# A change to a kernel

A Trainium2 kernel in raw Bass. Each change is traced through the code before it is run; then its result is given, and at the end why.

## The inputs

From the reference program:

~~~python
kernel_name = 'mk_cond_seq_d2_seqx_r8_4e9589'
~~~

The reference program's inputs, by name, type and shape:

~~~text
x: float32 [16, 128, 144]
cond_1152: float32 [16, 144]
L0_cond_w_adaln: float32 [144, 864]
L0_cond_b_adaln: float32 [864]
L0_cond_w_qkv: float32 [144, 432]
L0_cond_b_qkv: float32 [432]
L0_cond_w_proj: float32 [144, 144]
L0_cond_b_proj: float32 [144]
L0_cond_w_gate: float32 [144, 4]
L0_cond_w1: float32 [4, 144, 576]
L0_cond_b1: float32 [4, 576]
L0_cond_w2: float32 [4, 576, 144]
L0_cond_b2: float32 [4, 144]
L1_cond_ln1_w: float32 [144]
L1_cond_ln1_b: float32 [144]
L1_cond_wq: float32 [144, 144]
L1_cond_wk: float32 [144, 144]
L1_cond_wv: float32 [144, 144]
L1_cond_wo: float32 [144, 144]
L1_cond_wo_b: float32 [144]
L1_cond_ln2_w: float32 [144]
L1_cond_ln2_b: float32 [144]
L1_cond_fc1_w: float32 [144, 576]
L1_cond_fc1_b: float32 [576]
L1_cond_fc2_w: float32 [576, 144]
L1_cond_fc2_b: float32 [144]
L1_cond_ada_w: float32 [144, 864]
L1_cond_ada_b: float32 [864]
~~~

## The kernel

This version passes the check below. Parts that the changes do not touch are left out, as marked.

~~~python
from contextlib import ExitStack
import concourse.bass as bass
from concourse import mybir
ALU = mybir.AluOpType
ACT = mybir.ActivationFunctionType
AX = mybir.AxisListType
F32 = mybir.dt.float32
F32R = mybir.dt.float32r
BF16 = mybir.dt.bfloat16
P = 128
BATCH, SEQ, C = 16, 128, 144
HEADS, HD = 16, 9
EXPERTS, HID = 4, 576
SCALE = HD ** -0.5
EPS = (1e-6, 1e-5)
CM = P
CR = C - CM
SLOT = 32
NS = P // SLOT
G = 4
NG = BATCH // G
GT = G * SEQ
PAIRS = 2
HP = HEADS // PAIRS
HB = HP // 2
LEAD = 4
RING = 5
NP = PAIRS * BATCH
GP = PAIRS * G
OW = HD + 1
PARTS = 3
SROWS = PARTS * PARTS * HD
MROWS = SROWS + 2
CT = HD * HEADS
ROWS8 = 8 * HEADS
VW = 32
MT0 = EXPERTS * HID // P
MT1 = 5
MSET = (0, 1, 3, 4)
def build(nc, x, cond, w_adaln, b_adaln, w_qkv, b_qkv, w_proj, b_proj, w_gate, w1, b1, w2, b2,
          ln1_w, ln1_b, wq, wk, wv, wo, wo_b, ln2_w, ln2_b, fc1_w, fc1_b, fc2_w, fc2_b,
          ada_w, ada_b, out):
    qk_dram = nc.dram_tensor("qk_scratch", [2 * NG, 2, G, PARTS, CT, SEQ], BF16).ap()
    gate_dram = nc.dram_tensor("gate_scratch", [2, 2, BATCH, C], F32).ap()
    with ExitStack() as ctx:
        def sb(name, shape, dt=F32):
            return ctx.enter_context(nc.sbuf_tensor(name, shape, dt))
        def sem(name):
            return ctx.enter_context(nc.semaphore(name))
        s_pair = ctx.enter_context(nc.psum_tensor("s_pair", [P, 1024], F32))
        st_pair = ctx.enter_context(nc.psum_tensor("st_pair", [P, 1024], F32))
        bank = [s_pair[:, 0:512], s_pair[:, 512:1024], st_pair[:, 0:512], st_pair[:, 512:1024]]
        bank += [ctx.enter_context(nc.psum_tensor(f"bank{i}", [P, 512], F32))[:, :] for i in range(4, 8)]
        O_BANK, PREP, SMALL = (4, 5), bank[6], bank[7]
        REST_BANK = {0: bank[3], 1: bank[1], 3 * NG + 1: bank[1], 3 * NG + 2: bank[1], 3 * NG + 3: bank[1]}
        HALF = 3 * C
        MOD_BANK = (bank[0][:, 0:P], PREP[:, 0:P])
        MODT_BANK = ((bank[1], bank[4]), (bank[2], SMALL))
        QK_BANK = ((PREP, bank[1], bank[2]), (PREP, bank[4], bank[5]), (PREP,) * 3, (PREP,) * 3,
                   (PREP, bank[1], bank[2]), (PREP, bank[2], bank[3]), (PREP,) * 3, (PREP,) * 3)
        V_BANK = ((bank[3], SMALL),) + ((PREP, PREP),) * 3 + ((PREP, bank[3]),) + ((PREP, PREP),) * 3
        DOWN_BANK = bank[4], bank[5], SMALL
# ... lines 63 to 90 left out
        mod_sb = sb("mod_sb", [BATCH, 2, HALF])
        c_tmp = mod_sb[:, 0, :]
        g_att = sb("g_att", [P, G, C])
        g_mlp = sb("g_mlp", [P, G, C])
        sq = [sb(f"sq{l}", [P, 3 * C]) for l in range(2)]
        sqr = [sb(f"sqr{l}", [P, 3 * C]) for l in range(2)]
        bw = sb("bw", [P, EXPERTS, C])
        wqk_hi = [sb(f"wqk_hi{l}", [P, 2 * C], F32R) for l in range(2)]
        wqk_lo = [sb(f"wqk_lo{l}", [P, 2 * C], F32R) for l in range(2)]
        wqk_r = [sb(f"wqk_r{l}", [P, 2 * C], F32R) for l in range(2)]
        wv_r = [sb(f"wv_r{l}", [P, C], F32R) for l in range(2)]
        wo_m = [sb(f"wo_m{l}", [P, C]) for l in range(2)]
        wo_r = [sb(f"wo_r{l}", [P, C]) for l in range(2)]
        N0, N1 = EXPERTS * HID, HID
        w1_hi = sb("w1_hi", [P, N0], F32R)
        w1_lo = sb("w1_lo", [P, N0], F32R)
        w1_r = sb("w1_r", [P, N0], F32R)
        f1_hi = sb("f1_hi", [P, N1], F32R)
        f1_lo = sb("f1_lo", [P, N1], F32R)
        f1_r = sb("f1_r", [P, N1], F32R)
        sg = sb("sg", [P, SLOT])
        sgr = sb("sgr", [P, SLOT])
        w2_sb = sb("w2_sb", [P, EXPERTS * MT1, C])
        f2_sb = sb("f2_sb", [P, MT1, C])
        b2_sb = sb("b2_sb", [P, EXPERTS, C])
        hid = sb("hid", [P, MT0 * GT])
        hid4 = sb("hid4", [P, GT])
        NA = 6 * C
        ada_m = [hid[:, (2 * l) * NA:(2 * l + 1) * NA] for l in range(2)]
        ada_r = [hid[0:CR + 1, (2 * l + 1) * NA:(2 * l + 2) * NA] for l in range(2)]
        o = 4 * NA
        s1 = hid[:, o:o + N0]
        s1r = hid[:, o + N0:o + 2 * N0]
        o += 2 * N0
        sf = hid[:, o:o + N1]
        sfr = hid[:, o + N1:o + 2 * N1]
        parts = sb("parts", [P, 3, G, PARTS, SEQ], BF16)
        resid = sb("resid", [P, GT])
        QA = sb("QA", [P, G, HEADS, SEQ], BF16)
        KA = sb("KA", [P, G, HEADS, SEQ], BF16)
        HQ = HEADS * SEQ // 2
        fifth = [hid[:, i * HQ:(i + 1) * HQ].bitcast(BF16).rearrange("p (h t) -> p h t", h=HEADS)
                 for i in range(2)]
        QAs = [QA[:, j, :, :] for j in range(G)] + [fifth[0]]
        KAs = [KA[:, j, :, :] for j in range(G)] + [fifth[1]]
        V = sb("V", [P, 2 * G, HEADS, OW])
        mx = sb("mx", [P, HEADS])
        mp_pad = sb("mp_pad", [P, P], BF16)
        mp = mp_pad[:, 0:2 * HEADS].rearrange("p (s h) -> p s h", s=2)
        mT = sb("mT", [2 * HEADS, SEQ], BF16)
        pr = sb("pr", [P, 2, HP * SEQ])
        neg_one = pr[0:2, 0, 0:SEQ // 2].bitcast(BF16)
        osb = sb("osb", [P, 512])
        wp32, wr32 = resid[:, 0:2 * C], osb[:, 0:2 * C]
        first_resid = (resid, osb, pr[:, 1, 0:GT])
        later_resid = (resid, hid[:, 2 * HQ:2 * HQ + GT], hid[:, 2 * HQ + GT:2 * HQ + 2 * GT])
        rinv = sb("rinv", [P, HEADS])
        an = sb("an", [P, 2 * P])
        aT = sb("aT", [P, 2 * SEQ])
        tmp = sb("tmp", [P, C])
        lgT = sb("lgT", [P, SEQ])
        lg = sb("lg", [P, G, EXPERTS])
        lmax = sb("lmax", [P, G])
        beat = sb("beat", [P, EXPERTS, G, EXPERTS])
        cnt = sb("cnt", [P, G, EXPERTS])
        sel = sb("sel", [P, G, EXPERTS])
        dl = sb("dl", [P, G, EXPERTS])
        ex = sb("ex", [P, G, EXPERTS])
        es = sb("es", [P, G, EXPERTS])
        den = sb("den", [P, G])
        rden = sb("rden", [P, G])
        cw = sb("cw", [P, G, EXPERTS])
        bw2 = sb("bw2", [P, 2, C])
        bias4 = pr[:, 0, 0:G * C].rearrange("p (j c) -> p j c", j=G)
        acc = aT[:, 0:C]
        names = """rest_zero ld_x0 ld_x ld_c ld_ada0 ld_ada1 ld_ln ld_qkv0 ld_qkv1 ld_wo ld_s1 ld_w1 ld_f1 ld_w2
            zeroed pooled neg_st silu cond_T cond_c mod_mm mod_T mod_done gate_c gate_st wsplit qk_weights split_s
            stats_s sums_s vars_s aggr_s rstd_s normed T_done h_main h_hi h_lo h_rest r_hi h_ready
            v_weights qk_mm part_a part_r part_b part_c scr_w scr_rest v_mm v_ready m_first
            padded s_mm max_s msplit mt_mm mt_c m_ld st_mm exp_s pv_mm o_ev o_T rinv_s an_s a_T a_c
            proj_mm att_t x_att g_att_ld0 g_att_ld1 g_mlp_ld gate_x cw_b mix_s mod_read
            gl_mm gl_c lg_T gate_s gate_e cw_s b2_s w1_mm gelu w2_mm acc_s acc_g x_mlp
            f1_mm f1_gelu f2_mm f2_t st_out""".split()
        s = {n: sem(n) for n in names}
        qk_ld = [sem(f"qk_ld{j}") for j in range(RING)]
        half_ld = [sem(f"half_ld{h}") for h in range(PAIRS)]
        def need(eng, name, value):
            if isinstance(value, int) and value <= 0:
                return
            eng.wait_ge(s[name], value)
        def xt(t):
            return xs[:, t * C:(t + 1) * C]
        def prep_order(L, p):
            a0 = NG * L
            pre, first, mid, late, post = [], [], [], [], []
            for i in range(1, G + 2):
                n, a = place(2 * L + i // NG, i % NG), a0 + i
                if i < NG:
                    r = p - GP * i
                    early, joint = L == 0 and i == 1, L == 1 and i == 1
                    q = 0 if i == 1 else r
                    if i > 2 or L == 1:
                        if r == (-23 if i > 2 else -19):
                            first.append(("STATS", n))
                        if r == (-22 if i > 2 else -18):
                            first.append(("MOMENTS", n))
                        if r == (-20 if i > 2 else -17):
                            first.append(("APPLY", (n, (0, 1))))
                        if r == -16:
                            first.append(("APPLY", (n, (2, 3))))
                    if -11 <= q <= -9:
                        pre.append(("PART_R", (a, q + 11)))
                        mid.append(("PART_B", (a, q + 11)))
                        late.append(("STORE", (a, q + 11)))
                        if q > -11:
                            late.append(("STORE_R", (a, q + 11)))
                    if joint and p == -4:
                        late += [("QK", (a, 0)), ("QK", (a, 1))]
                    if joint and p == -3:
                        late.append(("QK", (a, 2)))
                        first += [("PART_R", (a, 0)), ("PART_R", (a, 1))]
                        mid += [("PART_B", (a, 0)), ("PART_B", (a, 1))]
                        late += [("STORE", (a, 0)), ("STORE", (a, 1)), ("STORE_R", (a, 1))]
                    if joint and p == -2:
                        first.append(("PART_R", (a, 2)))
                        mid.append(("PART_B", (a, 2)))
                        late += [("STORE", (a, 2)), ("STORE_R", (a, 2))]
                    if joint and p in (-2, -1):
                        late.append(("V", (a, p + 2)))
                    if early and p == -4:
                        for t in (1, 2):
                            late += [("QK", (a, t)), ("PART_R", (a, t))]
                    if early and p == -3:
                        late += [("PART_B", (a, t)) for t in range(PARTS)]
                    if early and p < -2:
                        late.append(("V", (a, p + 4)))
                    if early and p == -3:
                        first.append(("STATS", 2))
                    if early and p == -2:
                        first.append(("MOMENTS", 2))
                        late += [("LOAD", 3)] + [("STORE", (a, t)) for t in range(PARTS)]
                    if early and p in (-1, 0):
                        first.append(("APPLY", (2, (2 * p + 2, 2 * p + 3))))
                    if early and p == 0:
                        late += [("STORE_R", (a, 1)), ("STORE_R", (a, 2))]
                    if r == -15:
                        late.append(("H_MAIN", n))
                    if r == -14:
                        post.append(("H_REST", n))
                    if r == -13:
                        late.append(("H_SPLIT", n))
                    if -12 <= q <= -10:
                        late.append(("QK", (a, q + 12)))
                    if q in (-9, -8):
                        late.append(("V", (a, q + 9)))
                    if joint and p in (-1, 0):
                        late.append(("LOAD_Q" if p < 0 else "LOAD_K", G * a))
                    elif r in (-8 if i == 1 else -7, -6, -4, -2):
                        late.append(("LOAD", G * a + (r + 8) // 2))
                    if r == -1:
                        late.append(("G_ATT", (a, 0)))
                    if r == 3:
                        late.append(("G_ATT", (a, 1)))
                else:
                    r = p - 20 - (i - NG) * 7
                    if r == 0:
                        first.append(("STATS", n))
                    if r == 1:
                        first.append(("MOMENTS", n))
                    if r in (2, 3):
                        first.append(("APPLY", (n, (0, 1) if r == 2 else (2, 3))))
                    if i == NG and r == 4:
                        post.append(("H_MAIN", n))
                    if i == NG and r in (5, 7):
                        late.append(("H_REST" if r == 5 else "H_SPLIT", n))
            if p == (0 if L == 0 else -2):
                late += [("G_ATT", (a0, 0)), ("G_ATT", (a0, 1))]
            if L == 0:
                if p == 2:
                    late.append(("GATES", 1))
                if 23 <= p < 31:
                    late.append(("LATE", 4))
                if 9 <= p < 19:
                    mid.append(("ROUND_W", p - 9))
                if 11 <= p < 21:
                    late.append(("SPLIT_W", p - 11))
            if p == NP - 2:
                late.append(("G_MLP", NG * L))
            if p in (NP - 3, NP - 1):
                late.append(("UP_PE", (L, 0, (p - NP + 3) // 2)))
            return pre, first, mid, late, post
        def attention_step(L, p):
            B0, P0 = BATCH * L, NP * L
            b, h = p // PAIRS, p % PAIRS
            pre, first, mid, late, post = prep_order(L, p)
            yield from pre
            if L == 0 and p == 0:
                yield "KEEP_CLOCK", ("exp", 9)
            if p == 0:
                yield "SCORE", P0
            if h == 0 and 0 <= b + 1 < BATCH:
                yield "MAX_T", B0 + b + 1
            if L == 0 and p in (-2, 1):
                yield "KEEP_CLOCK", ("scores", 12 if p < 0 else 4)
            if p + LEAD < NP:
                yield "MAX", P0 + p + LEAD
            if p > 0:
                yield "SCORE", P0 + p
            yield from mid
            if h == 0 and 0 <= b - 2:
                yield "PROJ", B0 + b - 2
            if h == 1 and 0 <= b - 1:
                yield "OUT_T", B0 + b - 1
            yield from first
            yield from late
            if 0 <= p - 1:
                yield "PV", P0 + p - 1
            yield from post
            if h == 1 and 0 <= b - 1:
                yield "ATT_T", B0 + b - 1
        def attention_end(L):
            B1 = BATCH * (L + 1)
            yield "PV", NP * (L + 1) - 1
            yield "PROJ", B1 - 2
            yield "UP_PE", (L, 0, 2)
            yield "OUT_T", B1 - 1
            yield "GELU", (L, 0, 0)
            yield "UP_PE", (L, 0, 3)
            yield "ATT_T", B1 - 1
            yield "GELU", (L, 0, 1)
            yield "UP_PE", (L, 0, 4)
            yield "GELU", (L, 0, 2)
            yield "PROJ", B1 - 1
            yield "GELU", (L, 0, 3)
            yield "GELU", (L, 0, 4)
        UP_EARLY = 5
        def prologue(L):
            if L == 1:
                return
            yield "WEIGHTS_V", 0
            for t in range(PARTS):
                yield "QK", (0, t)
                yield "PART_R", (0, t)
            for t in range(PARTS):
                yield "PART_B", (0, t)
                yield "PART_C", (0, t)
                yield "STORE", (0, t)
            yield "GATES", 0
            yield "STATS", 1
            yield "MOMENTS", 1
            yield "APPLY", (1, (0, 1))
            yield "APPLY", (1, (2, 3))
            yield "MODT", (0, 1)
            yield "V", (0, 0)
            yield "V", (0, 1)
            yield "KEEP_CLOCK", ("norm", 20)
            yield "H_MAIN", 1
            yield "H_REST", 1
            yield "MOD", (1, 0)
            yield "SPLIT_M", 1
            yield "SPLIT_R", 1
            yield "MOD", (1, 1)
            yield "LOAD_H", 0
            yield "STORE_R", (0, 1)
            yield "STORE_R", (0, 2)
            yield "LOAD_H", 1
            yield "QK", (1, 0)
            yield "PART_R", (1, 0)
            yield "LOAD", 1
            yield "LOAD", 2
        def mlp_order(L, g):
            n = place(2 * L + 1, g)
            to_attention = L == 0 and g == NG - 1
            more, ahead = n + 1 < 4 * NG, n + 2 < 4 * NG
            a = NG
            if g > 0:
                yield "G_MLP", NG * L + g
            tiles = MT0 if L == 0 else MT1
            for m in range(tiles):
                if L == 0 and m == 4:
                    yield "LOGITS", g
                if not (g == 0 and m < UP_EARLY):
                    yield "UP", (L, g, m)
                if L == 0 and m == 6:
                    yield "LOGITS_T", g
                if L == 0 and g == 0 and m == 7:
                    yield "MODT", (1, 0)
                    yield "MODT", (1, 1)
                if L == 0 and m == 10:
                    yield "MIX", g
                if L == 0 and g == 1 and m == 11:
                    yield "WEIGHTS", 1
                if L == 0 and more and m == 10:
                    yield "H_MAIN", n + 1
                if L == 0 and more and m == 13:
                    yield "H_REST", n + 1
                if L == 1 and ahead and m == 2:
                    yield "STATS", n + 2
                    yield "MOMENTS", n + 2
                if L == 0 and g == 0 and m < 8:
                    yield "LATE", 2
                if L == 0 and g == NG - 2 and m in (7, 8):
                    yield ("STATS", "MOMENTS")[m - 7], n + 2
                if to_attention and m in (0, 2):
                    yield from (("LOAD", G * a + j) for j in (2 * (m // 2), 2 * (m // 2) + 1))
                if to_attention and m == 3:
                    yield "APPLY", (n + 1, (2, 3))
            if L == 0:
                yield "H_SPLIT", n + 1
            if L == 1 and more:
                yield "H_MAIN", n + 1
                yield "SPLIT_M", n + 1
                yield "H_REST", n + 1
            if L == 1:
                between = {0: [("APPLY", (n + 2, (0, 1)))] if ahead else [],
                           1: [("SPLIT_R", n + 1)] if more else [],
                           2: [("APPLY", (n + 2, (2, 3)))] if ahead else []}
            elif g < NG - 2:
                between = {0: [("STATS", n + 2)], 2: [("MOMENTS", n + 2)], 4: [("APPLY", (n + 2, (0, 1)))],
                           6: [("APPLY", (n + 2, (2, 3)))]}
            elif g == NG - 2:
                between = {0: [("QK", (a, t)) for t in range(3)]
                           + [("PART_R", (a, 0)), ("PART_B", (a, 0)), ("STORE", (a, 0))],
                           1: [("PART_R", (a, 1)), ("PART_B", (a, 1)), ("STORE", (a, 1)), ("STORE_R", (a, 1)),
                               ("PART_R", (a, 2)), ("PART_B", (a, 2)), ("STORE", (a, 2)), ("STORE_R", (a, 2)),
                               ("V", (a, 0)), ("V", (a, 1)), ("APPLY", (n + 2, (0, 1)))],
                           2: [("APPLY", (n + 2, (2, 3)))],
                           3: [("H_MAIN", n + 2)],
                           4: [("H_REST", n + 2)],
                           5: [("H_SPLIT", n + 2), ("STATS", n + 3)],
                           6: [("MOMENTS", n + 3)],
                           7: [("APPLY", (n + 3, (0, 1)))]}
            else:
                between = {i: attention_step(1, (i - 1) // 2 - LEAD) for i in (1, 3, 5, 7)}
            for i in range(G * (2 - L)):
                yield "DOWN", (L, g, i)
                yield from between.get(i, ())
            if L == 1:
                yield "OUT", g
        def program():
            for L in range(2):
                yield from prologue(L)
                for p in range(-LEAD if L == 0 else 0, NP):
                    yield from attention_step(L, p)
                yield from attention_end(L)
                for g in range(NG):
                    yield from mlp_order(L, g)
        def rows(t):
            return P if t > 0 else 2 * HEADS
        def by_batch(tile, n):
            return tile[0:n, :].rearrange("c (j t) -> c j t", j=G)
        def resid_of(a, t):
            return (first_resid if a % NG < 2 else later_resid)[t]
        def slot_of(B):
            return B % BATCH % RING
        def uses_of_slot(B):
            in_layer = (BATCH - 1 - slot_of(B)) // RING + 1
            return B // BATCH * in_layer + B % BATCH // RING + (0 if slot_of(B) == 0 else 1)
        def max_landed(B):
            if B % BATCH == 0:
                return "m_first", 16 * (B // BATCH + 1)
            return "m_ld", 16 * (B - B // BATCH)
        def last_in_slot(B):
            b = B % BATCH
            if b >= RING:
                return B - RING
            return -1 if B < BATCH else max(n for n in range(BATCH) if n % RING == b)
        def phase(n):
            if n in (2 * NG - 1, 2 * NG):
                return (2, 0) if n == 2 * NG - 1 else (1, NG - 1)
            return n // NG, n % NG
        def place(ph, g):
            n = NG * ph + g
            return 4 * NG - 1 - n if n in (2 * NG - 1, 2 * NG) else n
        def values_before(n):
            ph, g = phase(n)
            if ph % 2 == 0:
                return 2 * (NG * (ph // 2) + g)
            return 2 * NG * (ph // 2 + 1) + (2 if n == 2 * NG else 0)
        def need_inputs_used(eng, n):
            ph, g = phase(n - 1)
            need(eng, "v_mm", values_before(n))
            if n > 0 and ph % 2:
                need(eng, *(("w1_mm", MT0 * (g + 1)) if ph == 1 else ("f1_mm", MT1 * (g + 1))))
        def split_by_pool(n):
            ph, g = phase(n)
            return ph % 2 == 0 and g > 1
        def piece(k):
            return slice(k * HID, (k + 1) * HID)
        WPIECES = 10
        NADA = 16 * 3
        QK_LOADS = 16 * (1 + PARTS)
        NW2 = 16 * (2 * EXPERTS + 4)
        NLN = 16 * (4 + 4 * NS)
        NW1 = 16 * (2 + 2 * NS)
        NQKV = (16 * (1 + 2 * NS), 16 * (3 + 3 * NS))
        block = ctx.enter_context(nc.Block())
        @block.sync
        def _(sp):
            xv = x.rearrange("b p c -> p b c")
            xd = xs[:, :].rearrange("p (b c) -> p b c", c=C)
            sp.dma_start(c_nat[:, 0:C], cond).then_inc(s["ld_c"], 16)
            sp.dma_start(xd[:, 0:G], xv[:, 0:G]).then_inc(s["ld_x0"], 16)
            def load_ada(L, w, b):
                done = s[f"ld_ada{L}"]
                sp.dma_start(ada_m[L], w[0:CM, :]).then_inc(done, 16)
                sp.dma_start(ada_r[L][0:CR, :], w[CM:C, :]).then_inc(done, 16)
                sp.dma_start(ada_r[L][CR:CR + 1, :], b.unsqueeze(0)).then_inc(done, 16)
# ... lines 499 to 565 left out
            def store_parts(a, t):
                sp.wait_ge(s["part_c"], 3 * a + t + 1)
                if t > 0:
                    sp.dma_start(qk_dram[a, t - 1, 0, :, 0:ROWS8, :].rearrange("p c t -> c p t"),
                                 parts[0:ROWS8, t, 0, :, :]).then_inc(s["scr_w"], 16)
                    return
                for which in range(2):
                    sp.dma_start(qk_dram[a, which, :, :, ROWS8:CT, :].rearrange("j p c t -> c (j p) t"),
                                 parts[which * HEADS:(which + 1) * HEADS, t, :, :, :]
                                 .rearrange("c j p t -> c (j p) t")).then_inc(s["scr_w"], 16)
            def store_rest(a, t):
                sp.wait_ge(s["part_c"], 3 * a + t + 1)
                sp.dma_start(qk_dram[a, t - 1, 1:, :, 0:ROWS8, :].rearrange("j p c t -> c (j p) t"),
                             parts[0:ROWS8, t, 1:, :, :].rearrange("c j p t -> c (j p) t")
                             ).then_inc(s["scr_rest"], 16)
# ... lines 581 to 601 left out
            def load_k(B):
                a, j, k, rows3 = B // G, B % G, slot_of(B), PARTS * HD
                for p in range(PARTS):
                    r = p * rows3
                    sp.dma_start(KAs[k][r:r + rows3, :, :].rearrange("p h t -> p (h t)"),
                                 qk_dram[a, 1, j].rearrange("b (d h) t -> d b (h t)", h=HEADS)
                                 ).then_inc(qk_ld[k], 16)
# ... lines 609 to 620 left out
            def store_max(B):
                sp.wait_ge(s["mt_c"], B + 1)
                sp.dma_start(QAs[slot_of(B)][SROWS:MROWS, :, :], mT[:, :]).then_inc(s["m_ld"], 16)
            def load_gate_att(a, half):
                L, t = a // NG, G * (a % NG) + 2 * half
                need(sp, "x_att", G * (a - 1) + 2 * half + 2)
                if a % NG == 0 and half == 0:
                    sp.wait_ge(s["gate_st"], 16 * (L + 1))
                sp.dma_start(g_att[:, 2 * half:2 * half + 2, :],
                             gate_dram[L, 0, t:t + 2, :].partition_broadcast(P)).then_inc(s[f"g_att_ld{half}"], 16)
            def load_gate_mlp(m):
                L, t = m // NG, G * (m % NG)
                need(sp, "x_mlp", G * m)
                sp.dma_start(g_mlp[:, :, :],
                             gate_dram[L, 1, t:t + G, :].partition_broadcast(P)).then_inc(s["g_mlp_ld"], 16)
            def store_gates(L):
                sp.wait_ge(s["gate_c"], 2 * L + 2)
                sp.dma_start(gate_dram[L].rearrange("w b c -> b w c"),
                             mod_sb[:, :, 2 * C:]).then_inc(s["gate_st"], 16)
            def store_out(g):
                for t, n in ((G * g, G),) if g < NG - 1 else ((G * g, G - 1), (BATCH - 1, 1)):
                    sp.wait_ge(s["x_mlp"], BATCH + t + n)
                    sp.dma_start(out.rearrange("b p c -> p b c")[:, t:t + n, :],
                                 xs[:, t * C:(t + n) * C].rearrange("p (b c) -> p b c", c=C)).then_inc(s["st_out"], 16)
# ... lines 645 to 688 left out
            def inverse_deviation(n):
                pool.wait_ge(s["aggr_s"], n + 1)
                gp.tensor_tensor(rstd[:, :], var_eps[:, :], minus_half[:, :],
                                 ALU.pow).then_inc(s["rstd_s"], 1)
            def main_split(n):
                pool.wait_ge(s["h_hi"], n + 1)
                gp.tensor_tensor(hlo[:, :], h32[:, :], hhi[:, :].bitcast(F32), ALU.subtract).then_inc(s["h_lo"], 1)
                pool.wait_ge(s["h_lo"], n + 1)
            def rest_split(n):
                pool.wait_ge(s["r_hi"], n + 1)
                half = slice(2 * SLOT, P)
                gp.tensor_tensor(hR[half, :], r32[half, :], hR[half, :].bitcast(F32),
                                 ALU.subtract).then_inc(s["h_ready"], 1)
                pool.wait_ge(s["h_ready"], n + 1)
            def part_c(a, t):
                n = rows(t)
                pool.wait_ge(s["part_b"], 3 * a + t + 1)
                gp.tensor_tensor(parts[0:n, t, :, 2, :], by_batch(resid_of(a, t), n), parts[0:n, t, :, 1, :],
                                 ALU.subtract).then_inc(s["part_c"], 1)
                pool.wait_ge(s["part_c"], 3 * a + t + 1)
            def max_split(B):
                pool.wait_ge(s["max_s"], PAIRS * (B + 1))
                need(pool, "mt_mm", B)
                gp.tensor_copy(mp[:, 0, :], mx[:, :]).then_inc(s["msplit"], 1)
                pool.wait_ge(s["msplit"], 2 * B + 1)
                gp.tensor_tensor(mp[:, 1, :], mx[:, :], mp[:, 0, :], ALU.subtract).then_inc(s["msplit"], 1)
                pool.wait_ge(s["msplit"], 2 * B + 2)
            def residual_sum(B):
                t = B % BATCH
                pool.wait_ge(s["att_t"], B + 1)
                need(pool, "x_mlp", B // BATCH * BATCH)
                gp.tensor_tensor(xt(t), xt(t), tmp[:, :], ALU.add).then_inc(s["x_att"], 1)
                pool.wait_ge(s["x_att"], B + 1)
# ... lines 722 to 768 left out
        def _(act):
# ... lines 770 to 782 left out
            def h_rest(n):
                ph, g = phase(n)
                need(act, "T_done", 2 * n + 2)
                src = REST_BANK.get(n, PREP)
                for j in range(G):
                    t = G * g + j
                    last = sc.activation(r32[:, j * SEQ:(j + 1) * SEQ], src[:, j * SEQ:(j + 1) * SEQ],
                                         ACT.Identity, bias=b_rest[:, ph, t:t + 1], scale=a_rest[:, ph, t:t + 1])
                last.then_inc(s["h_rest"], 1)
            def h_round(n):
                need_inputs_used(act, n)
                act.wait_ge(s["h_main"], n + 1)
                sc.copy(hhi[:, :], h32[:, :]).then_inc(s["h_hi"], 1)
            def rest_round(n):
                act.wait_ge(s["h_rest"], n + 1)
                sc.copy(hR[:, :], r32[:, :]).then_inc(s["r_hi"], 1)
            def part_a(a, t, src):
                n = rows(t)
                if t < 2:
                    need(act, *(("scr_w", 64 * a) if t == 0 else ("scr_rest", 32 * a)))
                act.wait_ge(s["qk_mm"], 3 * a + t + 1)
                sc.copy(parts[0:n, t, :, 0, :], by_batch(src, n)).then_inc(s["part_a"], 1)
            def part_b(a, t):
                n = rows(t)
                act.wait_ge(s["part_r"], 3 * a + t + 1)
                sc.copy(parts[0:n, t, :, 1, :], by_batch(resid_of(a, t), n)).then_inc(s["part_b"], 1)
            def v_out(a, k, src):
                act.wait_ge(s["v_mm"], 2 * a + k + 1)
                if a == 0 and k == 0:
                    act.wait_ge(s["pooled"], 4)
                need(act, "pv_mm", GP * (a - 2) + PAIRS * 2 * (k + 1))
                b = G * (a % 2) + 2 * k
                sc.copy(V[:, b:b + 2, :, 0:HD].rearrange("p j h d -> p (j h) d"),
                        src[:, 0:2 * C].rearrange("p (h d) -> p h d", d=HD)).then_inc(s["v_ready"], 1)
            def m_out(B):
                act.wait_ge(s["mt_mm"], B + 1)
                need(act, *max_landed(B - 1))
                sc.copy(mT[:, :], SMALL[0:2 * HEADS, 0:SEQ // 2].bitcast(BF16)).then_inc(s["mt_c"], 1)
            def store_first_max(B):
                act.wait_ge(s["mt_c"], B + 1)
                sc.dma_start(QAs[slot_of(B)][SROWS:MROWS, :, :], mT[:, :]).then_inc(s["m_first"], 16)
            def exp_pair(Pn):
                act.wait_ge(s["st_mm"], Pn + 1)
                need(act, "pv_mm", Pn - 1)
                if Pn == NP:
                    act.wait_ge(s["acc_s"], 4 * BATCH)
                if Pn % NP == 1:
                    act.wait_ge(s["part_c"], 3 * NG * (Pn // NP) + 6)
                sc.activation(pr[:, Pn % 2, :], st_pair[:, :], ACT.Exp, scale=SCALE).then_inc(s["exp_s"], 1)
            def o_out(B):
                need(act, "pv_mm", PAIRS * (B + 1))
                need(act, "o_T", B)
                if B % BATCH == 0:
                    act.wait_ge(s["part_c"], 3 * NG * (B // BATCH) + 6)
                sc.copy(osb[:, :], bank[O_BANK[B % 2]][:, :]).then_inc(s["o_ev"], 1)
            def a_out(B):
                o_bank = bank[O_BANK[B % 2]]
                need(act, "a_T", B + 1)
                need(act, "proj_mm", B)
                sc.copy(aT[:, :], o_bank[:, 0:2 * SEQ]).then_inc(s["a_c"], 1)
            def mod_out(L, half):
                act.wait_ge(s["mod_mm"], 2 * L + half + 1)
                need(act, "gate_st", 16 * L)
                sc.copy(mod_sb[:, half, :], MODT_BANK[L][half][0:BATCH, 0:HALF]).then_inc(s["gate_c"], 1)
# ... lines 847 to 879 left out
            def logits_out(g):
                act.wait_ge(s["gl_mm"], g + 1)
                need(act, "lg_T", g)
                sc.copy(lgT[:, :], SMALL[:, 0:SEQ]).then_inc(s["gl_c"], 1)
# ... lines 884 to 941 left out
            def step(ins):
                done[0] += 1
                ins.then_inc(s["mod_done"], 1)
                dve.wait_ge(s["mod_done"], done[0])
# ... lines 946 to 963 left out
            def value_weights(L):
                step(v.tensor_copy(wv_r[L][:, :], sqr[L][:, 2 * C:3 * C]))
                v.scalar_tensor_tensor(wv_r[L][:, :], wv_r[L][:, :].bitcast(F32), low_slots[:, 0:1],
                                       sqr[L][:, 2 * C:3 * C], ALU.mult,
                                       ALU.add).then_inc(s["v_weights"], 1)
                dve.wait_ge(s["v_weights"], L + 1)
            def first_rest(n):
                dve.wait_ge(s["T_done"], 2 * n + 2)
                need(dve, "h_ready", n)
                src = REST_BANK[n]
                for j in range(G):
                    t = G * n + j
                    last = v.tensor_scalar(r32[:, j * SEQ:(j + 1) * SEQ], src[:, j * SEQ:(j + 1) * SEQ],
                                           a_rest[:, 0, t:t + 1], b_rest[:, 0, t:t + 1], ALU.mult, ALU.add)
                last.then_inc(s["h_rest"], 1)
            def first_part_c(a, t):
                n = rows(t)
                dve.wait_ge(s["part_b"], 3 * a + t + 1)
                v.tensor_tensor(parts[0:n, t, :, 2, :], by_batch(resid_of(a, t), n), parts[0:n, t, :, 1, :],
                                ALU.subtract).then_inc(s["part_c"], 1)
# ... lines 984 to 1059 left out
            def main_split(n):
                dve.wait_ge(s["h_hi"], n + 1)
                v.tensor_tensor(hlo[:, :], h32[:, :], hhi[:, :].bitcast(F32), ALU.subtract).then_inc(s["h_lo"], 1)
            def rest_split(n):
                dve.wait_ge(s["r_hi"], n + 1)
                half = slice(2 * SLOT, P)
                v.tensor_tensor(hR[half, :], r32[half, :], hR[half, :].bitcast(F32),
                                ALU.subtract).then_inc(s["h_ready"], 1)
            def part_r(a, t, src):
                n = rows(t)
                dve.wait_ge(s["part_a"], 3 * a + t + 1)
                if a % NG == 0 and t > 0:
                    need(dve, *(("o_T", BATCH * (a // NG)) if t == 1 else ("pv_mm", NP * (a // NG))))
                else:
                    need(dve, "part_c", 3 * (a - 1) + t + 1)
                v.tensor_tensor(by_batch(resid_of(a, t), n), by_batch(src, n), parts[0:n, t, :, 0, :],
                                ALU.subtract).then_inc(s["part_r"], 1)
            def row_max(Pn):
                B, h = Pn // PAIRS, Pn % PAIRS
                dve.wait_ge(s["s_mm"], Pn + 1)
                if h == 0:
                    need(dve, "msplit", 2 * B)
                src = st_pair if Pn in (1, 3) else s_pair
                v.tensor_reduce(mx[:, HP * h:HP * (h + 1)], src[:, :].rearrange("p (h k) -> p h k", k=SEQ),
                                AX.X, ALU.max).then_inc(s["max_s"], 1)
            def normalise(B):
                o_bank = bank[O_BANK[B % 2]]
                need(dve, "o_T", B + 1)
                ov = o_bank[:, :].rearrange("p (h w) -> p h w", w=SLOT)
                v.reciprocal(rinv[:, :], ov[:, :, HD]).then_inc(s["rinv_s"], 1)
                dve.wait_ge(s["rinv_s"], B + 1)
                need(dve, "a_T", B)
                v.tensor_tensor(an[:, 0:C].rearrange("p (h d) -> p h d", d=HD), ov[:, :, 0:HD],
                                rinv[:, :].unsqueeze(2).to_broadcast([P, HEADS, HD]),
                                ALU.mult).then_inc(s["an_s"], 1)
                dve.wait_ge(s["an_s"], B + 1)
            def attention_residual(B):
                a, j = B // G, B % G
                dve.wait_ge(s["proj_mm"], B + 1)
                need(dve, "x_att", B)
                if j % 2 == 0:
                    need(dve, f"g_att_ld{j // 2}", 16 * (a + 1))
                v.tensor_tensor(tmp[:, :], bank[O_BANK[B % 2]][:, 0:C], g_att[:, j, :],
                                ALU.mult).then_inc(s["att_t"], 1)
# ... lines 1104 to 1156 left out
            def experts_sum(g, j):
                t = G * g + j
                dve.wait_ge(s["acc_s"], 4 * t + 4)
                if t == 0:
                    dve.wait_ge(s["x_att"], BATCH)
                v.tensor_tensor(tmp[:, :], acc[:, :], g_mlp[:, j, :], ALU.mult).then_inc(s["acc_g"], 1)
                dve.wait_ge(s["acc_g"], t + 1)
                v.tensor_tensor(xt(t), xt(t), tmp[:, :], ALU.add).then_inc(s["x_mlp"], 1)
            def mlp_residual(g, j):
                t = G * g + j
                if j == 0:
                    need(dve, "g_mlp_ld", 16 * (NG + g + 1))
                need(dve, *(("x_att", 2 * BATCH) if isinstance(t, int) and t == 0
                            else ("x_mlp", BATCH + t)))
                dve.wait_ge(s["f2_mm"], t + 1)
                v.tensor_tensor(tmp[:, :], DOWN_BANK[t % 3][:, 0:C], g_mlp[:, j, :],
                                ALU.mult).then_inc(s["f2_t"], 1)
                dve.wait_ge(s["f2_t"], t + 1)
                v.tensor_tensor(xt(t), xt(t), tmp[:, :], ALU.add).then_inc(s["x_mlp"], 1)
# ... lines 1176 to 1250 left out
        def _(pe):
            te = nc.tensor
            def transposes(n, rest):
# ... lines 1254 to 1259 left out
                else:
                    need(pe, "h_rest", n)
                    if n == NG + 1:
                        pe.wait_ge(s["mod_read"], 4)
                    need(pe, *(("part_r", 1) if n == 1 else ("v_ready", values_before(n))))
                    need(pe, "normed", 4 * (n + 1))
                dst = REST_BANK.get(n, PREP) if rest else PREP
# ... lines 1267 to 1278 left out
                if first_of is not None:
                    pe.wait_ge(s["h_ready"], first_of + 1)
                return te.matmul(dst, rest[:, cols], hR[:, :], start=False, stop=True)
            def qk(a, t):
                L, dst = a // NG, QK_BANK[a][t]
                if t == 0:
                    pe.wait_ge(s["qk_weights"], L + 1)
                if a == NG and t == 1:
                    pe.wait_ge(s["gelu"], MT0 * (NG - 1))
                if a == NG + 1 and t == 1:
                    pe.wait_ge(s["gelu"], MT0 * NG)
                    pe.wait_ge(s["v_ready"], 2 * NG + 2)
                if a % NG > 1:
                    need(pe, "part_r", 3 * a + t)
                cols = slice((t - 1) * ROWS8, t * ROWS8) if t > 0 else slice(2 * ROWS8, 2 * C)
                product(dst[0:rows(t), :], wqk_hi[L], wqk_lo[L], wqk_r[L], cols,
                        place(2 * L, a % NG) if t == 0 else None).then_inc(s["qk_mm"], 1)
            def values(a, k):
                L, dst = a // NG, V_BANK[a][k]
                need(pe, "part_r", 3 * a + (1 if a % NG < 2 else 3))
                if k == 0:
                    need(pe, "v_weights", L + 1)
                if k == 1 and a % NG > 0:
                    pe.wait_ge(s["v_ready"], 2 * a + 1)
                for c in range(2):
                    j = 2 * k + c
                    tok = slice(j * SEQ, (j + 1) * SEQ)
                    te.matmul(dst[:, c * C:(c + 1) * C], h32[:, tok], sq[L][:, 2 * C:3 * C], start=True, stop=False)
                    last = te.matmul(dst[:, c * C:(c + 1) * C], hR[:, tok], wv_r[L][:, :], start=False, stop=True)
                last.then_inc(s["v_mm"], 1)
            def scores(Pn):
                B, h = Pn // PAIRS, Pn % PAIRS
                a, k = B // G, slot_of(B)
                need(pe, "max_s", Pn - 1 if Pn < 5 else Pn)
                if Pn % NP == 0:
                    pe.wait_ge(s["mod_read"], 2)
                    pe.wait_ge(s["part_r"], 3 * a + 3)
                    need(pe, "gelu", MT0 * NG * (a // NG))
                if Pn == 0:
                    pe.wait_ge(s["h_rest"], 2)
                if B == 0:
                    pe.wait_ge(half_ld[h], QK_LOADS)
                elif h == 0:
                    pe.wait_ge(qk_ld[k], QK_LOADS * uses_of_slot(B))
                dst = st_pair if Pn in (1, 3) else s_pair
                if Pn == 1:
                    pe.wait_ge(s["gate_c"], 3)
                    pe.wait_ge(s["v_ready"], 2)
                for i in range(HP):
                    last = te.matmul(dst[:, i * SEQ:(i + 1) * SEQ],
                                     QAs[k][0:SROWS, HP * h + i, :], KAs[k][0:SROWS, HP * h + i, :],
                                     start=True, stop=True)
                last.then_inc(s["s_mm"], 1)
            def scores_T(Pn):
                B, h = Pn // PAIRS, Pn % PAIRS
                k = slot_of(B)
                if Pn == 0:
                    need(pe, "neg_st", 16)
                    pe.wait_ge(s["max_s"], 4)
                if B % BATCH == RING - 1 and h == 0:
                    pe.wait_ge(s["neg_st"], 16 * (B // BATCH + 2))
                if Pn % NP == 0:
                    need(pe, "v_ready", 2 * NG * (Pn // NP) + 2)
                    need(pe, "gate_c", 4)
                if Pn == NP:
                    pe.wait_ge(s["part_r"], 3 * (NG + 1) + 3)
                need(pe, "exp_s", Pn)
                if h == 0:
                    need(pe, *max_landed(B))
                for i in range(HP):
                    last = te.matmul(st_pair[:, i * SEQ:(i + 1) * SEQ],
                                     KAs[k][0:MROWS, HP * h + i, :], QAs[k][0:MROWS, HP * h + i, :],
                                     start=True, stop=True)
                last.then_inc(s["st_mm"], 1)
            def weigh(Pn):
                B, h = Pn // PAIRS, Pn % PAIRS
                a, j = B // G, B % G
                pe.wait_ge(s["exp_s"], Pn + 1)
                if h == 0:
                    need(pe, "att_t", B - 1)
                    if B == BATCH:
                        pe.wait_ge(s["acc_s"], 4 * BATCH)
                    pe.wait_ge(s["v_ready"], 2 * a + j // 2 + 1)
                    if B % BATCH == 0:
                        need(pe, "part_r", 3 * a + 6)
                for i in range(HP):
                    c, q = i % NS, PAIRS * h + i // NS
                    last = te.matmul(bank[O_BANK[B % 2]][SLOT * c:SLOT * c + OW, q * SEQ:(q + 1) * SEQ],
                                     V[:, G * (a % 2) + j, HP * h + i, :], pr[:, Pn % 2, i * SEQ:(i + 1) * SEQ],
                                     start=True, stop=True)
                last.then_inc(s["pv_mm"], 1)
            def out_T(B):
                o_bank = bank[O_BANK[B % 2]]
                pe.wait_ge(s["o_ev"], B + 1)
                for q in range(4):
                    last = te.transpose(o_bank[:, q * SEQ:(q + 1) * SEQ], osb[:, q * SEQ:(q + 1) * SEQ],
                                        ident[:, :])
                last.then_inc(s["o_T"], 1)
            def max_T(B):
                pe.wait_ge(s["msplit"], 2 * B + 2)
                need(pe, "mt_c", B)
                if B % BATCH == 0:
                    need(pe, *(("gate_c", 4) if B == 0 else ("gate_s", 4 * NG)))
                te.transpose(SMALL[:, 0:SEQ // 2].bitcast(BF16), mp_pad[:, :],
                             identb[:, :]).then_inc(s["mt_mm"], 1)
            def att_T(B):
                o_bank = bank[O_BANK[B % 2]]
                pe.wait_ge(s["an_s"], B + 1)
                te.transpose(o_bank[:, 0:SEQ], an[:, 0:CM], ident[:, :])
                te.transpose(o_bank[:, SEQ:2 * SEQ], an[:, CM:2 * P], ident[:, :]).then_inc(s["a_T"], 1)
            def project(B):
                L, o_bank = B // BATCH, bank[O_BANK[B % 2]]
                if B == 0:
                    need(pe, "ld_wo", 16 * 6)
                pe.wait_ge(s["a_c"], B + 1)
                te.matmul(o_bank[:, 0:C], aT[:, SEQ:2 * SEQ], wo_r[L][:, :], start=True, stop=False)
                te.matmul(o_bank[:, 0:C], aT[:, 0:SEQ], wo_m[L][:, :], start=False,
                          stop=True).then_inc(s["proj_mm"], 1)
            def modulation(L, half):
                if half == 0:
                    pe.wait_ge(s[f"ld_ada{L}"], NADA)
                if L == 1:
                    need(pe, *(("part_r", 3) if half == 0 else ("v_ready", 2)))
                dst, cols = MODT_BANK[L][half][0:BATCH, 0:HALF], slice(half * HALF, (half + 1) * HALF)
                te.matmul(dst, cT[:, :], ada_m[L][:, cols], start=True, stop=False)
                te.matmul(dst, cTr[:, :], ada_r[L][:, cols], start=False, stop=True).then_inc(s["mod_mm"], 1)
            def modulation_T(L, half):
                pe.wait_ge(s["gate_c"], 2 * L + half + 1)
                if L == 1:
                    pe.wait_ge(s["h_rest"], NG + 1)
                bk, eye = MOD_BANK[L], ident[0:BATCH, 0:BATCH]
                for i in (2 * half, 2 * half + 1):
                    at = MSET[i] % 3 * C
                    te.transpose(bk[:, 16 * i:16 * i + 16], mod_sb[:, half, at:at + CM], eye)
                    rest = mod_sb[:, half, at + CM:at + CM + SLOT]
                    for n in range(NS):
                        last = te.matmul(bk[SLOT * n:SLOT * (n + 1), 64 + 16 * i:80 + 16 * i], rest, eye,
                                         start=True, stop=True)
                last.then_inc(s["mod_T"], 1)
            def setup():
                pe.wait_ge(s["pooled"], 2)
                pe.wait_ge(s["silu"], 2)
                te.transpose(SMALL[:, 0:BATCH], c_nat[:, 0:CM], ident[0:BATCH, 0:BATCH])
                te.transpose(SMALL[0:CR + 1, BATCH:2 * BATCH], c_nat[:, CM:C + 1],
                             ident[0:BATCH, 0:BATCH]).then_inc(s["cond_T"], 1)
                pe.wait_ge(s["cond_c"], 1)
                modulation(0, 0)
                modulation_T(0, 0)
                transposes(0, False)
                transposes(0, True)
                modulation(0, 1)
            def up(L, g, m):
                count, done, tiles = ("w1_mm", "gelu", MT0) if L == 0 else ("f1_mm", "f1_gelu", MT1)
                if m == 0:
                    if L == 0 and g == NG - 1:
                        pe.wait_ge(s["part_r"], 3 * NG + 3)
                        pe.wait_ge(s["v_ready"], 2 * NG + 2)
                    need(pe, "split_s", WPIECES)
                    need(pe, "max_s", NP * (L + 1))
                if m == 2:
                    need(pe, "exp_s", NP * (L + 1))
                need(pe, done, tiles * g + (m - 3 if m >= 4 else 0))
                n = P if L == 0 or m < 4 else HID - 4 * P
                hi, lo, rest = (w1_hi, w1_lo, w1_r) if L == 0 else (f1_hi, f1_lo, f1_r)
                last = product(bank[m % 4][0:n, :], hi, lo, rest, slice(m * P, m * P + n),
                               place(2 * L + 1, g) if m == 0 else None)
                last.then_inc(s[count], 1)
            def logits(g):
                need(pe, "mt_c", BATCH)
                need(pe, "gate_s", 4 * g)
                if g == 0:
                    pe.wait_ge(s["ld_w1"], NW1)
                for w, src in ((sg, h32), (sgr, r32)):
                    for j in range(G):
                        last = te.matmul(SMALL[SLOT * j:SLOT * (j + 1), 0:SEQ], w[:, :], src[:, j * SEQ:(j + 1) * SEQ],
                                         start=(w is sg), stop=(w is sgr))
                last.then_inc(s["gl_mm"], 1)
            def logits_T(g):
                pe.wait_ge(s["gl_c"], g + 1)
                te.transpose(SMALL[:, SEQ:2 * SEQ], lgT[:, :], ident[:, :]).then_inc(s["lg_T"], 1)
            def down_experts(g, j, pair):
                t = G * g + j
                if t == 0 and pair == 0:
                    pe.wait_ge(s["ld_w2"], NW2)
                    need(pe, "att_t", BATCH)
                tok = slice(j * SEQ, (j + 1) * SEQ)
                if j == 0:
                    need(pe, "gelu", MT0 * g + MT0 // 2 * (pair + 1))
                need(pe, "acc_s", 4 * t - 2 + 2 * pair)
                for e in (2 * pair, 2 * pair + 1):
                    dst = bank[O_BANK[pair]][:, (e % 2) * C:(e % 2 + 1) * C]
                    for i in range(MT1):
                        at = (e * HID // P + i) * GT + j * SEQ
                        last = te.matmul(dst, hid[:, at:at + SEQ], w2_sb[:, MT1 * e + i, :],
                                         start=(i == 0), stop=(i == MT1 - 1))
                last.then_inc(s["w2_mm"], 1)
            def keep_clock(at, n):
                if at in ("scores", "exp"):
                    pe.wait_ge(s["part_r"], 6)
                if at == "layer":
                    pe.wait_ge(s["v_ready"], 2 * NG + 2)
                dst = PREP if at == "layer" else bank[O_BANK[1]]
                for _ in range(n):
                    te.matmul(dst[:, :].rearrange("p (i t) -> p i t", i=G), identb[:, :],
                              identb[:, :].unsqueeze(1).to_broadcast([P, G, P]), start=True, stop=True)
            def down(g, j):
                t = G * g + j
                if t == 0:
                    need(pe, "att_t", 2 * BATCH)
                if j == 0:
                    need(pe, "f1_gelu", MT1 * (g + 1))
                need(pe, "f2_t", t - 2)
                if t == 2:
                    need(pe, "mt_c", 2 * BATCH)
                dst = DOWN_BANK[t % 3][:, 0:C]
                for m in range(MT1):
                    n = P if m < 4 else HID - 4 * P + 1
                    src = hid[:, m * GT + j * SEQ:m * GT + (j + 1) * SEQ] if m < 4 \
                        else hid4[0:n, j * SEQ:(j + 1) * SEQ]
                    last = te.matmul(dst, src, f2_sb[0:n, m, :], start=(m == 0), stop=(m == MT1 - 1))
                last.then_inc(s["f2_mm"], 1)
            setup()
            for what, i in program():
                if what == "H_MAIN":
                    transposes(i, False)
                if what == "H_REST":
                    transposes(i, True)
                if what == "QK":
                    qk(*i)
                if what == "V":
                    values(*i)
                if what == "MAX":
                    scores(i)
                if what == "MAX_T":
                    max_T(i)
                if what == "SCORE":
                    scores_T(i)
                if what == "PV":
                    weigh(i)
                if what == "OUT_T":
                    out_T(i)
                if what == "ATT_T":
                    att_T(i)
                if what == "PROJ":
                    project(i)
                if what == "MOD":
                    modulation(*i)
                if what == "MODT":
                    modulation_T(*i)
                if what in ("UP", "UP_PE"):
                    up(*i)
                if what == "LOGITS":
                    logits(i)
                if what == "LOGITS_T":
                    logits_T(i)
                if what == "KEEP_CLOCK":
                    keep_clock(*i)
                if what == "DOWN":
                    L, g, k = i
                    if L == 0:
                        down_experts(g, k // 2, k % 2)
                    else:
                        down(g, k)
_INS = ["x", "cond_1152",
        "L0_cond_w_adaln", "L0_cond_b_adaln", "L0_cond_w_qkv", "L0_cond_b_qkv", "L0_cond_w_proj",
        "L0_cond_b_proj", "L0_cond_w_gate", "L0_cond_w1", "L0_cond_b1", "L0_cond_w2", "L0_cond_b2",
        "L1_cond_ln1_w", "L1_cond_ln1_b", "L1_cond_wq", "L1_cond_wk", "L1_cond_wv", "L1_cond_wo",
        "L1_cond_wo_b", "L1_cond_ln2_w", "L1_cond_ln2_b", "L1_cond_fc1_w", "L1_cond_fc1_b",
        "L1_cond_fc2_w", "L1_cond_fc2_b", "L1_cond_ada_w", "L1_cond_ada_b"]
def kernel(**inputs):
    import numpy as np
    import concourse.bacc as bacc
    from concourse.bass_utils import run_bass_kernel_spmd
    nc = bacc.Bacc("TRN2", target_bir_lowering=False, num_devices=1)
    arrays, args = {}, []
    for name in _INS:
        a = np.ascontiguousarray(inputs[name])
        arrays[f"in_{name}"] = a
        args.append(nc.dram_tensor(f"in_{name}", a.shape, mybir.dt.from_np(a.dtype),
                                   kind="ExternalInput").ap())
    out = nc.dram_tensor("out", (BATCH, SEQ, C), F32, kind="ExternalOutput").ap()
    build(nc, *args, out)
    return run_bass_kernel_spmd(nc, [arrays], core_ids=[0]).results[0]["out"]
~~~

## The check

Each version is built for the chip and then run in the instruction-level simulator with its race detector on. The run must end, and the outputs must be finite and agree with the reference within bounds. A version can fail by a data race, a semaphore race, a deadlock, NaN or inf, wrong values, a read of memory that it has not written, or a refusal by the build. The simulator fills memory that was never written with NaN and refuses most reads of bytes that still belong to an earlier tile. The race detector takes semaphore waits and drains, with what follows from them, as order. Queue order serves between TensorE's matmuls and transposes, except in the row-tile case below; on another engine it does not order a compute instruction's write after an earlier compute instruction's read, whatever the distance. It also counts as data races, when nothing orders them, two engines on one PSUM bank and 32-partition quadrant, reads included; two matmuls from different row tiles of one tiling mode into one bank and quadrant; and two Pool instructions in which different Q7 cores both read or both write the same 16 partitions, the cores being counted from each operand's start partition. A wait on an engine's compute instruction covers its earlier compute instructions. Most reads of SBUF or PSUM bytes last written under another tensor's name are refused, padding included.

## Change 1, to the kernel above

~~~diff
--- before.py
+++ after.py
@@ -288,10 +288,14 @@
                 yield "KEEP_CLOCK", ("exp", 9)
             if p == 0:
                 yield "SCORE", P0
+            if L == 1 and p == 0:
+                yield "KEEP_CLOCK", ("layer", 5)
             if h == 0 and 0 <= b + 1 < BATCH:
                 yield "MAX_T", B0 + b + 1
             if L == 0 and p in (-2, 1):
                 yield "KEEP_CLOCK", ("scores", 12 if p < 0 else 4)
+            if L == 1 and p == 1:
+                yield "KEEP_CLOCK", ("layer", 4)
             if p + LEAD < NP:
                 yield "MAX", P0 + p + LEAD
             if p > 0:
~~~

### Trace

1. Hunk by hunk, there is a single hunk in `attention_step`.
 - After `yield "SCORE", P0`, for L == 1 and p == 0, it adds `KEEP_CLOCK ("layer", 5)`.
 - After the L == 0 keep-clock line, for L == 1 and p == 1, it adds `KEEP_CLOCK ("layer", 4)`.
 - On TensorE each item waits `v_ready` >= 2*NG+2 = 10, then writes all 512 columns of PREP (bank 6) from `identb`. No semaphore is incremented.

2. Legality. The output view is [128, 4, 128] fp32, 2 KiB, exactly one bank. Both operands are bf16 `identb`, the moving one broadcast with step 0. The same form already runs for "exp" and "scores" into bank 5. Each matmul has start=True and stop=True, so no old accumulation is involved. K and M are 128, so there is one full row tile. This closes.

3. Can the wait hang? `v_ready` 10 is the evacuation of V (4, 1). V (4, 0) and V (4, 1) are issued at g == NG-2 of layer 0's MLP, long before. `scores_T(32)`, directly before the first new item, already has `need(pe, "v_ready", 2 * NG * (Pn // NP) + 2)`, also 10. No cycle arises.

4. Who last used PREP before L = 1, p = 0? Steps p = -4..-1 of layer 1 run inside `mlp_order(0, 3)` through `between` at i = 1, 3, 5, 7. With a0 = 4, i = 1, the prepared group is a = 5:
 - p = -4: QK (5,0) into PREP, QK (5,1) into bank 2.
 - p = -3: QK (5,2) into bank 3.
 - p = -2: V (5,0), `V_BANK[5]` = (PREP, PREP).
 - p = -1: V (5,1), again PREP, columns 0 to 287.
 The reader is `v_out(5, 1, src)` on ScalarE: `act.wait_ge(s["v_mm"], 2 * a + k + 1)` = 12, a copy from `src[:, 0:2 * C]`, then `v_ready` becomes 12.

5. Is the QK (5,0) read closed? `part_a` and `part_r` of (5,0) read PREP. `values(5, 0)` waits `part_r` >= 3*5+1 = 16, and `scores_T(32)` later waits `part_r` >= 18. Both reads are finished. V (5,0) is also closed, because `values(5, 1)` waits `v_ready` >= 11.

6. Is the V (5,1) read closed before the first new matmul? The TensorE order is: `values(5,1)`, end of p = -1, `prologue(1)` yields nothing, p = 0 has an empty `pre` (for i = 2, r = -16 gives only APPLY), `scores_T(32)`, `keep_clock("layer", 5)`. The new wait is for 10, and this read reports 12. The value 10 was met before V (5,1) was issued, so it holds nothing back.

7. Do the waits of `scores_T(32)` cover it indirectly?
 - `part_r` 18 belongs to PART_R (5,2) at p = -2, before V (5,1).
 - `exp_s` 32 is the last exponential of layer 0.
 - `gate_c` 4 is old.
 - `max_landed(16)` is `m_first` 32, from `store_first_max(16)`. It needs `mt_c` 17, from MAX_T 16 at p = -2 (b = -1, h = 0), which precedes V (5,1) in the program. ScalarE's dispatch loop is left out, so the exact place of that DMA is not printed; its printed waits contain nothing about `v_out(5,1)`.
 TensorE queue order orders only its own instructions and gives nothing against a ScalarE read.

8. How does existing code guard the next PREP writer? H_MAIN 10 comes late at p = 1 and `transposes` has `need(pe, "v_ready", values_before(n))`; phase(10) = (2, 2), so values_before = 2*(4+2) = 12. The protected count is 12, two above the "layer" wait.

9. The second item, p = 1. Between the two come MAX_T 17 (`msplit` 36, `mt_c` 17) and MAX 36 (`max_s` 36). `mt_c` 17 is the p = -2 copy, and the other two come from Pool and VectorE. SCORE 33, whose `exp_s` 33 would follow v_out in ScalarE's order, comes after this item. It adds no protection and can meet the same read. At p = 1 the following H_MAIN is on the same engine, so nothing else is damaged.

10. Consequence. The Trainium skill's PSUM page says TensorE writing while ScalarE reads one bank and quadrant is a collision that hardware does not arbitrate. Here the same bytes are involved too: columns 0 to 287 in all four quadrants. If the write comes first, identity values enter V for batches 22 and 23 of the flat numbering.

11. Weighing. The build and semaphore progress look sound. The fault met first is the unordered write to PREP at L = 1, p = 0 against `v_out(5,1)`. The only reservation is the unprinted position of the first-max DMA in ScalarE's stream. The forecast is a data race.

Verdict before the run: it fails with a data race (chance of passing: 8 in 100).

### Result

The version failed with a data race.

~~~text
PsumBankConflict: PSUM bank conflict (core 0): Activation READ(bank6) and the earlier PE WRITE(bank6) both use PSUM bank 6, partitions 0-31, and nothing orders them: the earlier instruction is PE instruction #1897 and engine Activation is only synchronized with PE instructions through #1884.
Prior Instruction I-6313 :  PE Matmult out=[dt.float32@bank6_set:[[512, 128], [1, 512]]] in=[dt.bfloat16@identb_set:[[128, 128], [0, 4], [1, 128]], dt.bfloat16@identb_set:[[128, 128], [1, 128]]] start_tensor_calc=True stop_tensor_calc=True tile_size=(128, 128) tile_position=(0, 0) 
Current Instruction I-1838 : ACT TensorCopy wait:S[pv_mm]>=32 out=[dt.float32@V_set+960:[[1280, 128], [10, 32], [1, 9]]] in=[dt.float32@bank6_set:[[512, 128], [1, 288]]]  update:S[v_ready]++1
Prior Instruction Traceback:
  File 
~~~

## Trying a fix

Step 6 found it: PE #1897 writes bank6 under `v_ready` >= 10, while Activation I-1838, `v_out(5, 1)`, has still to read its 288 columns and only then brings `v_ready` to 12. The "layer" wait must ask for `2 * NG + 4`, which covers both new items.

~~~diff
--- before.py
+++ after.py
@@ -1481,5 +1481,5 @@
                     pe.wait_ge(s["part_r"], 6)
                 if at == "layer":
-                    pe.wait_ge(s["v_ready"], 2 * NG + 2)
+                    pe.wait_ge(s["v_ready"], 2 * NG + 4)
                 dst = PREP if at == "layer" else bank[O_BANK[1]]
                 for _ in range(n):
~~~

Count 12 is reached only by `v_out(5, 1)`, so its read ends before either item writes. Its inputs, `v_mm` 12 and `pv_mm` 32, come from earlier TensorE work. The increment to 13 needs V (6, 0), issued after the wait, so no semaphore race follows. A deadlock would need ScalarE to place that copy behind later TensorE work in its unprinted dispatch, which is unlikely. H_MAIN 10 already waits for 12. Chance of passing: 91 in 100.

The patched version passed the check.

The run confirms that a wait for 12 gives an order the detector accepts and that no deadlock follows; the patched version was not run on a chip. The patch cures the fault. Both added items stay, and the first gives up only its possible overlap with the copy in `v_out(5, 1)`. The forecast's word on ScalarE's unprinted dispatch was a guess, marked as unlikely; the finished run bears it out. No other printed place needs mending.

## Why change 1 failed

The rule that decides comes from the check: two engines on one PSUM bank and quadrant need an order from waits or drains, and queue order on TensorE gives none against a ScalarE read. Before the change the next writer of PREP was `transposes(10, False)`, whose need for `("v_ready", values_before(n))` protected the copy; the head of that branch is left out, so that it serves n = 10 is inferred.

On a chip, the Trainium skill's PSUM page calls a TensorE write beside a ScalarE read a `PSUM_COLLISION` with wrong data. Harm is possible whenever the copy is late (not run).

The trace in hindsight. Step 6 decided it, and its count holds: the wait for 10 was met before `values(5, 1)`, whose read reports 12. Recounted without difference: `values_before(10)` = 12, `max_landed(16)` = 32, `part_r` 18, and flat batches 22 and 23. The failing run settles step 7's doubt about the unprinted place of the first-max DMA in ScalarE's stream: it gives no order after `v_out(5, 1)`. Step 9's claim about the second item is not shown separately. If waits are not counted, 8 score matmuls and 5 clock matmuls lead from 1884 to 1897, so the message likely names the last matmul of the first item. Step 9's list is incomplete: `scores(36)` also waits for `qk_ld[2]`, and the waits in front of those loads are left out, so that this path gives no order after `v_out(5, 1)` is not shown by the printed lines.

To carry over. When filler matmuls are added into a shared PSUM bank, find the last accesses to that bank by other engines at the insertion point and check that a wait, directly or through what follows from other waits, covers them. A wait for an earlier count that the stream has already passed does not.
